# Rebalanced interleaving of projection and graph matmul groups, with layer-norm work and rstd rescheduled, in a raw five-engine attention + GCN kernel

A Trainium2 kernel in raw Bass, reviewed for correctness before it was run.

## The reference

~~~python
import numpy as np
import jax
import jax.numpy as jnp
def _softmax(x, axis=-1):
    return jax.nn.softmax(x, axis=axis)
def _gelu(x):
    return jax.nn.gelu(x, approximate=True)
def _silu(x):
    return jax.nn.silu(x)
def _sigmoid(x):
    return jax.nn.sigmoid(x)
def _layernorm(x, axis=-1, eps=1e-5):
    m = jnp.mean(x, axis=axis, keepdims=True)
    v = jnp.var(x, axis=axis, keepdims=True)
    return (x - m) / jnp.sqrt(v + eps)
def _scatter_add(tgt, idx, src, axis=0):
    return tgt.at[idx].add(src)
def _segment_sum(src, seg, n):
    return jax.ops.segment_sum(src, seg, n)
kernel_name = 'mk_adj_preln_d2_adj_512_a17071'
def setup_inputs(seed: int = 0):
    np.random.seed(seed)
    _w = jnp.asarray
    def _rec_inputs():
        import jax
        import jax.numpy as jnp
        _gk = jax.random.key(seed)
        x = -0.0002928 + 1 * jax.random.normal(jax.random.fold_in(_gk, 1), (32, 512, 512), jnp.float32)
        _a = jax.random.bernoulli(jax.random.fold_in(_gk, 2), 0.015625, (512, 512))
        _a = jnp.logical_or(_a, jnp.eye(512, dtype=bool))
        _af = _a.astype(jnp.float32)
        adj = _af
        return x, adj
    x, adj = _rec_inputs()
    def _L0_gnn_setup():
        import jax, jax.numpy as jnp
        import numpy as np
        B, N, D = (4, 2048, 512)
        H, HD = (8, 64)
        key = jax.random.key(seed)
        ks = jax.random.split(key, 6)
        x = jax.random.normal(ks[0], (B, N, D), dtype=jnp.float32)
        adj = (jax.random.uniform(ks[1], (N, N)) < 0.1).astype(jnp.float32)
        adj = jnp.maximum(adj, jnp.eye(N, dtype=jnp.float32))
        s = 0.02
        Wq = jax.random.normal(ks[2], (D, H * HD), dtype=jnp.float32) * s
        Wk = jax.random.normal(ks[3], (D, H * HD), dtype=jnp.float32) * s
        Wv = jax.random.normal(ks[4], (D, H * HD), dtype=jnp.float32) * s
        bq = jnp.zeros((H * HD,), dtype=jnp.float32)
        bk = jnp.zeros((H * HD,), dtype=jnp.float32)
        bv = jnp.zeros((H * HD,), dtype=jnp.float32)
        return {'x': x, 'adj': adj, 'Wq': Wq, 'bq': bq, 'Wk': Wk, 'bk': bk, 'Wv': Wv, 'bv': bv}
    _L0_gnn_all = _L0_gnn_setup()
    _L0_gnn_in = {k: v for k, v in _L0_gnn_all.items() if k in ('Wq', 'bq', 'Wk', 'bk', 'Wv', 'bv', )}
    del _L0_gnn_all
    def _L1_gnn_setup():
        import jax, jax.numpy as jnp
        import numpy as np
        B, N, F_IN, F_OUT = (16, 2048, 512, 512)
        key = jax.random.key(seed)
        k1, k2, k3 = jax.random.split(key, 3)
        x = jax.random.normal(k1, (B, N, F_IN), dtype=jnp.float32)
        adj = jax.random.uniform(k2, (N, N), dtype=jnp.float32)
        bound = np.sqrt(6.0 / F_OUT)
        weight = jax.random.uniform(k3, (F_IN, F_OUT), dtype=jnp.float32, minval=-bound, maxval=bound)
        bias = jnp.zeros((F_OUT,), dtype=jnp.float32)
        return {'x': x, 'adj': adj, 'weight': weight, 'bias': bias}
    _L1_gnn_all = _L1_gnn_setup()
    _L1_gnn_in = {k: v for k, v in _L1_gnn_all.items() if k in ('weight', 'bias', )}
    del _L1_gnn_all
    return {
        "x": x,
        "adj": adj,
        "L0_gnn_Wq": _L0_gnn_in["Wq"],
        "L0_gnn_bq": _L0_gnn_in["bq"],
        "L0_gnn_Wk": _L0_gnn_in["Wk"],
        "L0_gnn_bk": _L0_gnn_in["bk"],
        "L0_gnn_Wv": _L0_gnn_in["Wv"],
        "L0_gnn_bv": _L0_gnn_in["bv"],
        "L1_gnn_weight": _L1_gnn_in["weight"],
        "L1_gnn_bias": _L1_gnn_in["bias"],
    }
def reference(x, adj, L0_gnn_Wq, L0_gnn_bq, L0_gnn_Wk, L0_gnn_bk, L0_gnn_Wv, L0_gnn_bv, L1_gnn_weight, L1_gnn_bias):
    import jax
    import jax.numpy as jnp
    def _L0_gnn_ref(x, adj, Wq, bq, Wk, bk, Wv, bv):
        import jax, jax.numpy as jnp
        import numpy as np
        B, N, D = (4, 2048, 512)
        H, HD = (8, 64)
        b, n, _ = x.shape
        q = (x @ Wq + bq).reshape(b, n, H, HD)
        k = (x @ Wk + bk).reshape(b, n, H, HD)
        v = (x @ Wv + bv).reshape(b, n, H, HD)
        scores = jnp.einsum('bihd,bjhd->bhij', q, k) / jnp.sqrt(jnp.float32(HD))
        mask = jnp.where(adj == 0, jnp.float32(-1000000000.0), jnp.float32(0.0))
        scores = scores + mask[None, None, :, :]
        weights = jax.nn.softmax(scores, axis=-1)
        out = jnp.einsum('bhij,bjhd->bihd', weights, v)
        return out.reshape(b, n, H * HD)
    def _L1_gnn_ref(x, adj, weight, bias):
        import jax, jax.numpy as jnp
        import numpy as np
        B, N, F_IN, F_OUT = (16, 2048, 512, 512)
        deg = adj.sum(axis=1)
        deg_inv_sqrt = jnp.where(deg > 0, jax.lax.rsqrt(deg), 0.0)
        norm_adj = adj * deg_inv_sqrt[:, None] * deg_inv_sqrt[None, :]
        support = jnp.einsum('bni,io->bno', x, weight)
        output = jnp.einsum('nm,bmo->bno', norm_adj, support)
        return output + bias
    h = jnp.maximum(_layernorm(x, axis=-1), 0.0)
    x = x + _L0_gnn_ref(h, adj, L0_gnn_Wq, L0_gnn_bq, L0_gnn_Wk, L0_gnn_bk, L0_gnn_Wv, L0_gnn_bv)
    h = jnp.maximum(_layernorm(x, axis=-1), 0.0)
    x = x + _L1_gnn_ref(h, adj, L1_gnn_weight, L1_gnn_bias)
    return x
_drawn_inputs = setup_inputs
def setup_inputs(seed=0):
    import zlib
    import numpy as np
    out = dict(_drawn_inputs(seed))
    spreads = {'L0_gnn_bq': (0.0, 0.8),
     'L0_gnn_bk': (0.0, 0.8),
     'L0_gnn_bv': (0.0, 0.1),
     'L1_gnn_bias': (0.0, 0.1)}
    factors = {'L0_gnn_Wq': 8.0, 'L0_gnn_Wk': 8.0}
    for name, (base, spread) in spreads.items():
        noise = np.random.default_rng([zlib.crc32(name.encode()), seed]).standard_normal(out[name].shape)
        drawn = base * np.exp(spread * noise) if base else spread * noise
        out[name] = jnp.asarray(drawn.astype(out[name].dtype))
    for name, factor in factors.items():
        out[name] = (out[name] * factor).astype(out[name].dtype)
    return out
~~~

## The kernel before

This version passed the check below.

~~~python
from contextlib import ExitStack
import concourse.bass as bass
from concourse import mybir
BATCH, TOK, DIM = 32, 512, 512
HEADS, HD = 8, 64
P = 128
TB = TOK // P
CB = DIM // P
PAIRS = HEADS // 2
GB = HEADS * TB
EPS = 1e-5
HI, LO = 0, 1
TERMS = ((HI, HI), (HI, LO), (LO, HI))
SCALE = HD ** -0.5
MASKED = 1e9
F32 = mybir.dt.float32
F32R = mybir.dt.float32r
ALU = mybir.AluOpType
ACT = mybir.ActivationFunctionType
AX_X = mybir.AxisListType.X
PLAN = (
    (("K", 1, 0), ("Q", 1, 0), ("V", 2, 0)),
    (("K", 2, 0), ("Q", 2, 0)),
    (("V", 3, 0), ("G", 0, -1)),
    (("K", 3, 0), ("Q", 3, 0), ("X", 0, 1), ("G", 1, -1)),
    (("X", 1, 1), ("G", 2, -1), ("X", 2, 1), ("G", 3, -1), ("X", 3, 1)),
    (("L", 0, -1), ("K", 0, 1), ("Q", 0, 1)),
    (("L", 1, -1), ("L", 2, -1)),
    (("L", 3, -1), ("V", 0, 1), ("V", 1, 1)),
)
BEFORE = tuple(("X", c, 0) for c in range(CB)) + tuple(("A", m, 0) for m in range(TB)) + (
    ("K", 0, 0), ("Q", 0, 0), ("V", 0, 0), ("V", 1, 0))
AFTER = tuple(("G", i, -1) for i in range(CB)) + tuple(("L", n, -1) for n in range(TB))
def parts(group):
    return (None,) if group[0] in "XA" else tuple(range(4))
def quarters(first, last):
    run = [("V", 0, 0), ("V", 1, 0)]
    out = []
    for step in PLAN:
        mine = []
        for g in step:
            if (first and g[2] < 0) or (last and g[2] > 0):
                continue
            mine += [(g, len(run) % 2, run[-2], c, c == parts(g)[-1]) for c in parts(g)]
            run.append(g)
        out.append([mine[q * len(mine) // TB:(q + 1) * len(mine) // TB] for q in range(TB)])
    return out
def ended_before(todo, h, q, first):
    if (h, q) == (0, 0):
        return [] if first else [(("V", 1, 0), 1, None, 3, True)]
    return (todo[h][q - 1] if q else todo[h - 1][TB - 1])[-1:]
def ended_within(todo, h, q):
    return todo[h][q][:-1]
def straight(names, before):
    run = list(before)
    out = []
    for g in names:
        out += [(g, len(run) % 2, run[-2], c, c == parts(g)[-1]) for c in parts(g)]
        run.append(g)
    return out
def gnn_layers(nc, x, adj, wq, bq, wk, bk, wv, bv, w1, b1, out):
    with ExitStack() as ctx:
        def sb(name, shape, dt=F32):
            return ctx.enter_context(nc.sbuf_tensor(name, shape, dt))
        def bank(name):
            return ctx.enter_context(nc.psum_tensor(name, [P, 512], F32))
        def sem(name):
            return ctx.enter_context(nc.semaphore(name))
        WK = sb("WK", [P, 2, CB, DIM], F32R)
        WQ = sb("WQ", [P, 2, CB, DIM], F32R)
        WV = sb("WV", [P, 2, CB, DIM], F32R)
        W1 = sb("W1", [P, 2, CB, DIM], F32R)
        AT = sb("AT", [P, 2, TB, TOK], F32R)
        mask = sb("mask", [P, TB, TOK])
        bv_rows = sb("bv_rows", [P, DIM])
        b1_rows = sb("b1_rows", [P, DIM])
        bk_cols = sb("bk_cols", [P, PAIRS])
        bq_cols = sb("bq_cols", [P, PAIRS])
        ident = sb("ident", [P, P])
        hn = sb("hn", [P, TB, DIM])
        hT = sb("hT", [P, 2, CB, TOK], F32R)
        QS = sb("QS", [P, 2, 2, TOK], F32R)
        KS = sb("KS", [P, 2, 2, 2, TOK], F32R)
        VS = sb("VS", [P, TB, HEADS, 2, HD], F32R)
        probs = sb("probs", [P, 2, TB, TOK])
        PT = sb("PT", [P, TB, 2, TOK], F32R)
        osum = sb("osum", [P, TB, P])
        acc = sb("acc", [P, TB, DIM])
        res = sb("res", [P, TB, DIM])
        H1 = sb("H1", [P, 2, CB, TB, P], F32R)
        nmin = sb("nmin", [P, HEADS, TB])
        sums = sb("sums", [P, HEADS, TB])
        half = sb("half", [P, TB])
        deg = sb("deg", [P, TB])
        dpos = sb("dpos", [P, TB])
        dis = sb("dis", [P, TB])
        ln = [dict(stats=sb(f"stats{n}", [P, TB, 6]), mv=sb(f"mv{n}", [P, TB, 2]),
                   var=sb(f"var{n}", [P, TB]), rstd=sb(f"rstd{n}", [P, TB])) for n in range(2)]
        score_bank = [bank(f"score_bank{i}") for i in range(2)]
        turn_bank = [bank(f"turn_bank{i}") for i in range(2)]
        group_bank = [bank(f"group_bank{i}") for i in range(2)]
        o_bank = [bank(f"o_bank{i}") for i in range(2)]
        x_loaded, acc_loaded = sem("x_loaded"), sem("acc_loaded")
        adj_loaded, cols_loaded, rows_loaded = sem("adj_loaded"), sem("cols_loaded"), sem("rows_loaded")
        wk_loaded, wq_loaded, wv_loaded, w1_loaded = (sem(f"w{n}_loaded") for n in "kqv1")
        k_doubled = sem("k_doubled")
        res_free = sem("res_free")
        consts_ready, ident_ready, w_hi, w_split = sem("consts_ready"), sem("ident_ready"), sem("w_hi"), sem("w_split")
        w_scaled, bq_scaled = sem("w_scaled"), sem("bq_scaled")
        deg_step, deg_pow, dis_ready, adj_scaled, mask_ready = (
            sem(n) for n in ("deg_step", "deg_pow", "dis_ready", "adj_scaled", "mask_ready"))
        psum_ready = {k: sem(f"{k}_psum") for k in "XAKQVGL"}
        hi_ready = {k: sem(f"{k}_hi") for k in "XAKQVG"}
        done = {k: sem(f"{k}_done") for k in "XAKQVGL"}
        dve_gate = sem("dve_gate")
        stats_done = [sem(f"stats_done{n}") for n in range(2)]
        moments_done = [sem(f"moments_done{n}") for n in range(2)]
        var_done = [sem(f"var_done{n}") for n in range(2)]
        rstd_done = [sem(f"rstd_done{n}") for n in range(2)]
        normed = [sem(f"normed{n}") for n in range(2)]
        h1_hi, h1_done = sem("h1_hi"), sem("h1_done")
        scores_ready, masked, exp_done = sem("scores_ready"), sem("masked"), sem("exp_done")
        turned, pt_hi, pt_done, pv_done = sem("turned"), sem("pt_hi"), sem("pt_done"), sem("pv_done")
        o_lower, o_done = sem("o_lower"), sem("o_done")
        o_turned, rsums_done, att_done, att_added = sem("o_turned"), sem("rsums_done"), sem("att_done"), sem("att_added")
        acc_biased, res_ready = sem("acc_biased"), sem("res_ready")
        def need(eng, s, count):
            if not isinstance(count, int) or count > 0:
                eng.wait_ge(s, count)
        def nth(group, b):
            kind, i, db = group
            return 4 * (b + db) + i + 1
        x_rows = x.rearrange("b (t p) d -> b p t d", p=P)
        out_rows = out.rearrange("b (t p) d -> b p t d", p=P)
        block = ctx.enter_context(nc.Block())
        @block.sync
        def _(sp):
            sp.dma_start(hn[:], x_rows[0]).then_inc(x_loaded, 16)
            sp.dma_start(probs[:, 0], wk.rearrange("(c p) n -> p c n", p=P)).then_inc(wk_loaded, 16)
            sp.dma_start(probs[:, 1], wq.rearrange("(c p) n -> p c n", p=P)).then_inc(wq_loaded, 16)
            sp.dma_start(bk_cols[:], bk.rearrange("(c p) -> p c", p=P), allow_slow_non_contiguous=True).then_inc(cols_loaded, 16)
            sp.dma_start(bq_cols[:], bq.rearrange("(c p) -> p c", p=P), allow_slow_non_contiguous=True).then_inc(cols_loaded, 16)
            sp.dma_start(mask[:], adj.rearrange("(t p) n -> p t n", p=P)).then_inc(adj_loaded, 16)
            sp.dma_start(acc[:], wv.rearrange("(c p) n -> p c n", p=P)).then_inc(wv_loaded, 16)
            sp.dma_start(res[:], w1.rearrange("(c p) n -> p c n", p=P)).then_inc(w1_loaded, 16)
            sp.dma_start(bv_rows[:], bv.partition_broadcast(P)).then_inc(rows_loaded, 16)
            sp.dma_start(b1_rows[:], b1.partition_broadcast(P)).then_inc(res_free, 16)
            def double_k(b, p):
                sp.wait_ge(done["K"], 4 * b + p + 1)
                sp.dma_start(KS[HD:P, p % 2, 0].bitcast(F32), KS[0:HD, p % 2, 0].bitcast(F32)).then_inc(k_doubled, 16)
                sp.dma_start(KS[0:HD, p % 2, 1].bitcast(F32), KS[HD:P, p % 2, 1].bitcast(F32)).then_inc(k_doubled, 16)
            def load_acc(b):
                need(sp, h1_done, TB * b)
                sp.dma_start(acc[:], x_rows[b]).then_inc(acc_loaded, 16)
            def store(b):
                for n in range(TB):
                    sp.wait_ge(done["L"], 4 * b + n + 1)
                    sp.dma_start(out_rows[b, :, n], res[:, n]).then_inc(res_free, 16)
            def batch(b, first=False, last=False):
                if not last:
                    sp.wait_ge(psum_ready["X"], CB * (b + 1))
                    sp.dma_start(hn[:], x_rows[b + 1]).then_inc(x_loaded, 16)
                double_k(b, 1)
                double_k(b, 2)
                if not first:
                    load_acc(b)
                double_k(b, 3)
                if not last:
                    double_k(b + 1, 0)
                if not first:
                    store(b - 1)
            sp.wait_ge(w_split, 3)
            load_acc(0)
            double_k(0, 0)
            batch(0, first=True)
            with sp.Fori(1, BATCH - 1) as b:
                batch(b)
            batch(BATCH - 1, last=True)
            store(BATCH - 1)
            sp.wait_ge(res_free, 16 + 16 * TB * BATCH)
        @block.tensor
        def _(pe):
            def product(psum, wide, moving, c, stop, cols=slice(0, 512)):
                for n, (l, r) in enumerate(TERMS):
                    mm = nc.tensor.matmul(psum[:, cols], wide(l), moving(r),
                                          start=(c == 0 and n == 0), stop=(stop and n == 2))
                return mm
            def piece(group, bank, before, c, ends, b):
                kind, i, db = group
                psum = group_bank[bank]
                if not c:
                    if before is not None:
                        pe.wait_ge(done[before[0]], nth(before, b))
                    if kind in "KQV":
                        pe.wait_ge(done["X"], CB * (b + db + 1))
                    elif kind == "X":
                        pe.wait_ge(normed[0], TB * (b + db + 1))
                    elif kind == "A":
                        pe.wait_ge(adj_scaled, 1)
                    elif kind == "G":
                        pe.wait_ge(h1_done, TB * (b + db + 1))
                    elif kind == "L":
                        pe.wait_ge(done["G"], CB * (b + db + 1))
                if kind in "KQ":
                    w = WK if kind == "K" else WQ
                    mm = product(psum, lambda s: w[:, s, c, P * i:P * i + P], lambda s: hT[:, s, c], c, ends)
                elif kind == "V":
                    j = 2 * (i % 2) + c // 2
                    cols = slice(256 * (c // 2), 256 * (c // 2) + 256)
                    for k in (2 * (c % 2), 2 * (c % 2) + 1):
                        mm = product(psum, lambda s: hT[:, s, k, P * j:P * j + P],
                                     lambda s: WV[:, s, k, 256 * (i // 2):256 * (i // 2) + 256], k, k == CB - 1, cols)
                elif kind == "G":
                    mm = product(psum, lambda s: H1[:, s, i, c], lambda s: AT[:, s, c], c, ends)
                elif kind == "L":
                    mm = product(psum, lambda s: H1[:, s, c, i], lambda s: W1[:, s, c], c, ends)
                else:
                    src = hn if kind == "X" else res
                    for t in range(TB):
                        mm = nc.tensor.transpose(psum[:, P * t:P * t + P], src[:, t, P * i:P * i + P], ident[:])
                if ends:
                    mm.then_inc(psum_ready[kind], 1)
            def scores(b, h, i):
                g, pair = GB * b + TB * h + i, h // 2
                if i == 0 and h % 2 == 0:
                    pe.wait_ge(done["Q"], PAIRS * b + pair + 1)
                    pe.wait_ge(k_doubled, 32 * (PAIRS * b + pair + 1))
                need(pe, exp_done, g - 1)
                for s in (HI, LO):
                    mm = nc.tensor.matmul(score_bank[i % 2][:], QS[:, pair % 2, h % 2, P * i:P * i + P],
                                          KS[:, pair % 2, h % 2, s], start=(s == HI), stop=(s == LO))
                mm.then_inc(scores_ready, 1)
            def turn(b, h, j):
                k = GB * b + TB * h + j
                if j == 0:
                    pe.wait_ge(exp_done, GB * b + TB * (h + 1))
                need(pe, pt_done, k - 1)
                for i in range(TB):
                    mm = nc.tensor.transpose(turn_bank[j % 2][:, P * i:P * i + P],
                                             probs[:, h % 2, i, P * j:P * j + P], ident[:])
                mm.then_inc(turned, 1)
            def weigh(b, h, j):
                k = GB * b + TB * h + j
                if j == 0:
                    if h % 2 == 0:
                        need(pe, o_done, HEADS * b + h - 1)
                    else:
                        need(pe, att_done, PAIRS * b + h // 2)
                    if h % 4 == 0:
                        pe.wait_ge(done["V"], 4 * b + 2 * (h // 4) + 2)
                pe.wait_ge(pt_done, k + 1)
                for s in (HI, LO):
                    mm = nc.tensor.matmul(o_bank[h % 2][:], VS[:, j, h].rearrange("p s d -> p (s d)"), PT[:, j, s],
                                          start=(j == 0 and s == HI), stop=(j == TB - 1 and s == LO))
                mm.then_inc(pv_done, 1)
            def turn_out(b, p):
                pe.wait_ge(o_done, HEADS * b + 2 * p + 2)
                for i in range(TB):
                    mm = nc.tensor.transpose(o_bank[1][:, P * i:P * i + P], osum[:, i], ident[:])
                mm.then_inc(o_turned, 1)
            def batch(b, first=False, last=False):
                todo = quarters(first, last)
                for h in range(HEADS):
                    for q in range(TB):
                        if h + 1 < HEADS:
                            scores(b, h + 1, q)
                        elif not last:
                            scores(b + 1, 0, q)
                        for part in todo[h][q]:
                            piece(*part, b)
                        turn(b, h, q)
                        if q > 1:
                            weigh(b, h, q - 2)
                        elif h > 0:
                            weigh(b, h - 1, q + 2)
                        elif not first:
                            weigh(b - 1, HEADS - 1, q + 2)
                        if q == 3 and h % 2 == 0:
                            if h > 0:
                                turn_out(b, h // 2 - 1)
                            elif not first:
                                turn_out(b - 1, PAIRS - 1)
            pe.wait_ge(ident_ready, 1)
            for part in straight(BEFORE, (None, None)):
                if part[0] in (("K", 0, 0), ("Q", 0, 0), ("V", 0, 0)):
                    pe.wait_ge(w_split, {"K": 1, "Q": 2, "V": 3}[part[0][0]])
                piece(*part, 0)
            for q in range(TB):
                scores(0, 0, q)
            pe.wait_ge(w_split, 4)
            pe.wait_ge(done["A"], TB)
            batch(0, first=True)
            with pe.Fori(1, BATCH - 1) as b:
                batch(b)
            batch(BATCH - 1, last=True)
            weigh(BATCH - 1, HEADS - 1, TB - 2)
            weigh(BATCH - 1, HEADS - 1, TB - 1)
            turn_out(BATCH - 1, PAIRS - 1)
            for part in straight(AFTER, (("L", 2, -2), ("L", 3, -2))):
                piece(*part, BATCH)
        @block.scalar
        def _(act):
            def split_hi(w, raw, s, count):
                act.wait_ge(s, count)
                nc.scalar.copy(w[:, HI], raw).then_inc(w_hi, 1)
            def group_hi(group, bank, before, c, ends, b):
                kind, i, db = group
                psum = group_bank[bank]
                if kind == "L" or not ends:
                    return
                act.wait_ge(psum_ready[kind], nth(group, b))
                if kind in "KQ":
                    need(act, scores_ready, 2 * TB * (PAIRS * (b + db) + i - 1))
                    for e in range(2):
                        rows = slice(HD * e, HD * e + HD)
                        to = KS[rows, i % 2, e, HI] if kind == "K" else QS[rows, i % 2, e]
                        cols = bk_cols if kind == "K" else bq_cols
                        last = nc.scalar.activation(to, psum[rows, :], ACT.Identity, bias=cols[rows, i:i + 1])
                elif kind == "V":
                    need(act, pv_done, GB * (b + db - 1) + GB // 2 * (i // 2 + 1))
                    j, h = 2 * (i % 2), HEADS // 2 * (i // 2)
                    last = nc.scalar.copy(VS[:, j:j + 2, h:h + 4, HI],
                                          psum[:].rearrange("p (j h d) -> p j h d", j=2, d=HD))
                elif kind == "X":
                    last = nc.scalar.activation(hT[:, HI, i], psum[:], ACT.Relu)
                elif kind == "G":
                    last = nc.scalar.copy(H1[:, HI, i].rearrange("p t n -> p (t n)"), psum[:])
                elif kind == "A":
                    last = nc.scalar.mul(AT[:, HI, i], psum[:], dis[:, i:i + 1])
                last.then_inc(hi_ready[kind], 1)
            def exponent(b, h, i):
                g = GB * b + TB * h + i
                act.wait_ge(masked, g + 1)
                if i == 0:
                    need(act, turned, TB * (HEADS * b + h - 1))
                nc.scalar.activation(probs[:, h % 2, i], score_bank[i % 2][:], ACT.Exp, scale=-1.0,
                                     bias=nmin[:, h, i:i + 1], accum_out=sums[:, h, i:i + 1]).then_inc(exp_done, 1)
            def pt_hi_part(b, h, j):
                k = GB * b + TB * h + j
                act.wait_ge(turned, k + 1)
                need(act, pv_done, k - 3)
                nc.scalar.copy(PT[:, j, HI], turn_bank[j % 2][:]).then_inc(pt_hi, 1)
            def o_lower_half(b, h):
                act.wait_ge(pv_done, GB * b + TB * (h + 1))
                need(act, att_added, PAIRS * b + h // 2)
                rows = slice(HD * (h % 2), HD * (h % 2) + HD)
                nc.scalar.copy(osum[rows].rearrange("p i n -> p (i n)"), o_bank[h % 2][HD:P, :]).then_inc(o_lower, 1)
            def h1_hi_part(b, t):
                act.wait_ge(normed[1], TB * b + t + 1)
                nc.scalar.activation(H1[:, HI, :, t], acc[:, t].rearrange("p (c n) -> p c n", n=P),
                                     ACT.Relu).then_inc(h1_hi, 1)
            def batch(b, first=False, last=False):
                todo = quarters(first, last)
                for h in range(HEADS):
                    for q in range(TB):
                        if q == 2:
                            if h > 0:
                                o_lower_half(b, h - 1)
                            elif not first:
                                o_lower_half(b - 1, HEADS - 1)
                        if q > 0:
                            pt_hi_part(b, h, q - 1)
                        elif h > 0:
                            pt_hi_part(b, h - 1, TB - 1)
                        elif not first:
                            pt_hi_part(b - 1, HEADS - 1, TB - 1)
                        for part in ended_before(todo, h, q, first):
                            group_hi(*part, b)
                        if h + 1 < HEADS:
                            exponent(b, h + 1, q)
                        elif not last:
                            exponent(b + 1, 0, q)
                        for part in ended_within(todo, h, q):
                            group_hi(*part, b)
                        if not first and (h, q) == (2, 0):
                            h1_hi_part(b - 1, 0)
                            h1_hi_part(b - 1, 1)
                        if not first and (h, q) == (2, 1):
                            h1_hi_part(b - 1, 2)
                            h1_hi_part(b - 1, 3)
            split_hi(WK, probs[:, 0], wk_loaded, 16)
            split_hi(WQ, probs[:, 1], w_scaled, 1)
            split_hi(WV, acc[:], wv_loaded, 16)
            split_hi(W1, res[:], w1_loaded, 16)
            act.wait_ge(bq_scaled, 1)
            act.wait_ge(cols_loaded, 32)
            act.wait_ge(dis_ready, 1)
            for part in straight(BEFORE, (None, None)):
                group_hi(*part, 0)
            act.wait_ge(w_split, 2)
            for q in range(TB):
                exponent(0, 0, q)
            batch(0, first=True)
            with act.Fori(1, BATCH - 1) as b:
                batch(b)
            batch(BATCH - 1, last=True)
            pt_hi_part(BATCH - 1, HEADS - 1, TB - 1)
            o_lower_half(BATCH - 1, HEADS - 1)
            for t in range(TB):
                h1_hi_part(BATCH - 1, t)
            for part in straight(AFTER, (("L", 2, -2), ("L", 3, -2))):
                group_hi(*part, BATCH)
        @block.vector
        def _(dve):
            def split_lo(w, raw, count):
                dve.wait_ge(w_hi, count)
                nc.vector.tensor_tensor(w[:, LO], raw, w[:, HI].bitcast(F32), ALU.subtract).then_inc(w_split, 1)
            def group_lo(group, bank, before, c, ends, b):
                kind, i, db = group
                psum = group_bank[bank]
                if not ends:
                    return
                if kind == "L":
                    dve.wait_ge(psum_ready["L"], nth(group, b))
                    last = nc.vector.tensor_tensor(res[:, i], psum[:], res[:, i], ALU.add)
                else:
                    dve.wait_ge(hi_ready[kind], nth(group, b))
                if kind in "KQ":
                    for e in range(2):
                        rows, other = slice(HD * e, HD * e + HD), slice(HD * (1 - e), HD * (1 - e) + HD)
                        hi = KS[rows, i % 2, e, HI] if kind == "K" else QS[rows, i % 2, e]
                        lo = KS[rows, i % 2, e, LO] if kind == "K" else QS[other, i % 2, e]
                        cols = bk_cols if kind == "K" else bq_cols
                        last = nc.vector.scalar_tensor_tensor(lo, psum[rows, :], cols[rows, i:i + 1],
                                                              hi.bitcast(F32), ALU.add, ALU.subtract)
                elif kind == "V":
                    j, h = 2 * (i % 2), HEADS // 2 * (i // 2)
                    last = nc.vector.tensor_tensor(VS[:, j:j + 2, h:h + 4, LO],
                                                   psum[:].rearrange("p (j h d) -> p j h d", j=2, d=HD),
                                                   VS[:, j:j + 2, h:h + 4, HI].bitcast(F32), ALU.subtract)
                elif kind == "X":
                    last = nc.vector.scalar_tensor_tensor(hT[:, LO, i], psum[:], 0.0, hT[:, HI, i].bitcast(F32),
                                                          ALU.max, ALU.subtract)
                elif kind == "G":
                    last = nc.vector.tensor_tensor(H1[:, LO, i].rearrange("p t n -> p (t n)"), psum[:],
                                                   H1[:, HI, i].rearrange("p t n -> p (t n)").bitcast(F32),
                                                   ALU.subtract)
                elif kind == "A":
                    last = nc.vector.scalar_tensor_tensor(AT[:, LO, i], psum[:], dis[:, i:i + 1],
                                                          AT[:, HI, i].bitcast(F32), ALU.mult, ALU.subtract)
                last.then_inc(done[kind], 1)
            def mask_scores(b, h, i):
                dve.wait_ge(scores_ready, GB * b + TB * h + i + 1)
                nc.vector.sem_inc(dve_gate, 1)
                nc.vector.tensor_tensor_reduce(score_bank[i % 2][:], score_bank[i % 2][:], mask[:, i], 1.0, 3.4e38,
                                               ALU.add, ALU.min, nmin[:, h, i:i + 1]).then_inc(masked, 1)
            def pt_lo_part(b, h, j):
                dve.wait_ge(pt_hi, GB * b + TB * h + j + 1)
                nc.vector.tensor_tensor(PT[:, j, LO], turn_bank[j % 2][:], PT[:, j, HI].bitcast(F32),
                                        ALU.subtract).then_inc(pt_done, 1)
            def o_add(b, h):
                dve.wait_ge(o_lower, HEADS * b + h + 1)
                rows = slice(HD * (h % 2), HD * (h % 2) + HD)
                both = osum[rows].rearrange("p i n -> p (i n)")
                nc.vector.tensor_tensor(both, o_bank[h % 2][0:HD, :], both, ALU.add).then_inc(o_done, 1)
            def invert_sums(b, p):
                dve.wait_ge(exp_done, 2 * TB * (PAIRS * b + p + 1))
                nc.vector.reciprocal(sums[:, 2 * p:2 * p + 2], sums[:, 2 * p:2 * p + 2]).then_inc(rsums_done, 1)
            def normalise_out(b, p):
                dve.wait_ge(rsums_done, PAIRS * b + p + 1)
                dve.wait_ge(o_turned, PAIRS * b + p + 1)
                nc.vector.tensor_tensor(
                    osum[:].rearrange("p i (h d) -> p i h d", d=HD),
                    o_bank[1][:].rearrange("p (i h d) -> p i h d", i=TB, d=HD),
                    sums[:, 2 * p:2 * p + 2].rearrange("p h i -> p i h").unsqueeze(3).to_broadcast([P, TB, 2, HD]),
                    ALU.mult).then_inc(att_done, 1)
            def ln_stats(n, b, src, t):
                nc.vector.bn_stats(ln[n]["stats"][:, t], src[:, t]).then_inc(stats_done[n], 1)
            def ln_moments(n, b):
                for t in range(TB):
                    if t == 0:
                        dve.wait_ge(stats_done[n], TB * (b + 1))
                        nc.vector.sem_inc(dve_gate, 1)
                    nc.vector.bn_aggr(ln[n]["mv"][:, t], ln[n]["stats"][:, t]).then_inc(moments_done[n], 1)
                dve.wait_ge(moments_done[n], TB * (b + 1))
                nc.vector.tensor_scalar(ln[n]["var"][:], ln[n]["mv"][:, :, 1], EPS, None, ALU.add).then_inc(var_done[n], 1)
            def ln_apply(n, b, src):
                dve.wait_ge(rstd_done[n], b + 1)
                for t in range(TB):
                    nc.vector.tensor_scalar(src[:, t], src[:, t], ln[n]["mv"][:, t, 0:1], ln[n]["rstd"][:, t:t + 1],
                                            ALU.subtract, ALU.mult).then_inc(normed[n], 1)
            def h1_lo_part(b, t):
                dve.wait_ge(h1_hi, TB * b + t + 1)
                nc.vector.scalar_tensor_tensor(H1[:, LO, :, t], acc[:, t].rearrange("p (c n) -> p c n", n=P), 0.0,
                                               H1[:, HI, :, t].bitcast(F32), ALU.max, ALU.subtract).then_inc(h1_done, 1)
            def batch(b, first=False, last=False):
                todo = quarters(first, last)
                for h in range(HEADS):
                    for q in range(TB):
                        if h + 1 < HEADS:
                            mask_scores(b, h + 1, q)
                        elif not last:
                            mask_scores(b + 1, 0, q)
                        if q > 0:
                            pt_lo_part(b, h, q - 1)
                        elif h > 0:
                            pt_lo_part(b, h - 1, TB - 1)
                        elif not first:
                            pt_lo_part(b - 1, HEADS - 1, TB - 1)
                        if q == 2:
                            if h > 0:
                                o_add(b, h - 1)
                            elif not first:
                                o_add(b - 1, HEADS - 1)
                        if h % 2 == 1 and (h > 1 or not first):
                            bb, p = (b, h // 2 - 1) if h > 1 else (b - 1, PAIRS - 1)
                            if q == 0:
                                invert_sums(bb, p)
                                normalise_out(bb, p)
                        for part in ended_before(todo, h, q, first):
                            group_lo(*part, b)
                        for part in ended_within(todo, h, q):
                            group_lo(*part, b)
                        if not first:
                            ln_x1(b - 1, h, q)
                        if not last:
                            ln_x(b + 1, h, q)
            def ln_x1(b, h, q):
                if (h, q) == (1, 1):
                    dve.wait_ge(att_added, PAIRS * (b + 1))
                    for t in range(TB):
                        ln_stats(1, b, acc, t)
                if (h, q) == (1, 2):
                    ln_moments(1, b)
                if (h, q) == (1, 3):
                    dve.wait_ge(res_ready, b + 1)
                    ln_apply(1, b, acc)
                if (h, q) == (2, 0):
                    h1_lo_part(b, 0)
                    h1_lo_part(b, 1)
                if (h, q) == (2, 1):
                    h1_lo_part(b, 2)
                    h1_lo_part(b, 3)
            def ln_x(b, h, q):
                if (h, q) == (0, 0):
                    dve.wait_ge(x_loaded, 16 * (b + 1))
                if h == 0:
                    ln_stats(0, b, hn, q)
                if (h, q) == (1, 0):
                    ln_moments(0, b)
                if (h, q) == (3, 0):
                    ln_apply(0, b, hn)
            nc.vector.memset(half[:], -0.5).then_inc(consts_ready, 1)
            dve.wait_ge(x_loaded, 16)
            for t in range(TB):
                ln_stats(0, 0, hn, t)
            ln_moments(0, 0)
            dve.wait_ge(wq_loaded, 16)
            nc.vector.tensor_scalar(probs[:, 1], probs[:, 1], -SCALE, None, ALU.mult).then_inc(w_scaled, 1)
            dve.wait_ge(cols_loaded, 32)
            nc.vector.tensor_scalar(bq_cols[:], bq_cols[:], -SCALE, None, ALU.mult).then_inc(bq_scaled, 1)
            dve.wait_ge(adj_loaded, 16)
            nc.vector.tensor_reduce(deg[:], mask[:], AX_X, ALU.add).then_inc(deg_step, 1)
            dve.wait_ge(deg_step, 1)
            nc.vector.tensor_scalar(dpos[:], deg[:], 0.0, None, ALU.is_gt).then_inc(deg_step, 1)
            dve.wait_ge(deg_step, 2)
            nc.vector.tensor_scalar(deg[:], deg[:], 1.1754944e-38, None, ALU.max).then_inc(deg_step, 1)
            ln_apply(0, 0, hn)
            split_lo(WK, probs[:, 0], 1)
            split_lo(WQ, probs[:, 1], 2)
            split_lo(WV, acc[:], 3)
            split_lo(W1, res[:], 4)
            dve.wait_ge(deg_pow, 1)
            nc.vector.tensor_tensor(dis[:], dis[:], dpos[:], ALU.mult).then_inc(dis_ready, 1)
            dve.wait_ge(dis_ready, 1)
            dve.wait_ge(w_split, 4)
            for t in range(TB):
                last = nc.vector.tensor_scalar(res[:, t], mask[:, t], dis[:, t:t + 1], None, ALU.mult)
            last.then_inc(adj_scaled, 1)
            dve.wait_ge(adj_scaled, 1)
            nc.vector.tensor_scalar(mask[:], mask[:], 0.0, MASKED, ALU.is_equal, ALU.mult).then_inc(mask_ready, 1)
            for part in straight(BEFORE, (None, None)):
                group_lo(*part, 0)
            dve.wait_ge(mask_ready, 1)
            for q in range(TB):
                mask_scores(0, 0, q)
            batch(0, first=True)
            with dve.Fori(1, BATCH - 1) as b:
                batch(b)
            batch(BATCH - 1, last=True)
            group_lo(("L", 3, -1), 1, None, 3, True, BATCH - 1)
            pt_lo_part(BATCH - 1, HEADS - 1, TB - 1)
            o_add(BATCH - 1, HEADS - 1)
            invert_sums(BATCH - 1, PAIRS - 1)
            normalise_out(BATCH - 1, PAIRS - 1)
            dve.wait_ge(att_added, PAIRS * BATCH)
            for t in range(TB):
                ln_stats(1, BATCH - 1, acc, t)
            ln_moments(1, BATCH - 1)
            dve.wait_ge(res_ready, BATCH)
            ln_apply(1, BATCH - 1, acc)
            for t in range(TB):
                h1_lo_part(BATCH - 1, t)
            for part in straight(AFTER, (("L", 2, -2), ("L", 3, -2))):
                group_lo(*part, BATCH)
        @block.gpsimd
        def _(pool):
            def rstd(n, b):
                pool.wait_ge(var_done[n], b + 1)
                nc.gpsimd.tensor_tensor(ln[n]["rstd"][:], ln[n]["var"][:], half[:], ALU.pow).then_inc(rstd_done[n], 1)
            def add_bv(b):
                pool.wait_ge(acc_loaded, 16 * (b + 1))
                nc.gpsimd.tensor_tensor(acc[:], acc[:], bv_rows[:].unsqueeze(1).to_broadcast([P, TB, DIM]),
                                        ALU.add).then_inc(acc_biased, 1)
            def add_attention(b, p):
                pool.wait_ge(att_done, PAIRS * b + p + 1)
                if p == 0:
                    pool.wait_ge(acc_biased, b + 1)
                cols = slice(P * p, P * p + P)
                nc.gpsimd.tensor_tensor(acc[:, :, cols], acc[:, :, cols], osum[:], ALU.add).then_inc(att_added, 1)
            def add_bias(b):
                pool.wait_ge(att_added, PAIRS * (b + 1))
                pool.wait_ge(res_free, 16 + 16 * TB * b)
                nc.gpsimd.tensor_tensor(res[:], acc[:], b1_rows[:].unsqueeze(1).to_broadcast([P, TB, DIM]),
                                        ALU.add).then_inc(res_ready, 1)
            def batch(b, first=False, last=False):
                if not first:
                    add_attention(b - 1, PAIRS - 1)
                    add_bias(b - 1)
                    rstd(1, b - 1)
                    add_bv(b)
                add_attention(b, 0)
                if not last:
                    rstd(0, b + 1)
                add_attention(b, 1)
                add_attention(b, 2)
            nc.gpsimd.memset(ident[:], 0.0).then_inc(consts_ready, 1)
            pool.wait_ge(consts_ready, 2)
            nc.gpsimd.affine_select(out=ident[:], in_=ident[:], compare_op=ALU.not_equal, fill=1.0, base=0,
                                    pattern=[[-1, P]], channel_multiplier=1).then_inc(ident_ready, 1)
            rstd(0, 0)
            pool.wait_ge(deg_step, 3)
            nc.gpsimd.tensor_tensor(dis[:], deg[:], half[:], ALU.pow).then_inc(deg_pow, 1)
            pool.wait_ge(rows_loaded, 16)
            add_bv(0)
            batch(0, first=True)
            with pool.Fori(1, BATCH - 1) as b:
                batch(b)
            batch(BATCH - 1, last=True)
            add_attention(BATCH - 1, PAIRS - 1)
            add_bias(BATCH - 1)
            rstd(1, BATCH - 1)
_INS = ['x', 'adj', 'L0_gnn_Wq', 'L0_gnn_bq', 'L0_gnn_Wk', 'L0_gnn_bk', 'L0_gnn_Wv', 'L0_gnn_bv',
        'L1_gnn_weight', 'L1_gnn_bias']
def kernel(**inputs):
    import numpy as _np
    import concourse.bacc as _bacc
    from concourse import mybir as _mybir
    from concourse.bass_utils import run_bass_kernel_spmd as _run
    nc = _bacc.Bacc("TRN2", target_bir_lowering=False, num_devices=1, dynamic_dma_scratch_size=512)
    arrays, args = {}, []
    for name in _INS:
        a = _np.ascontiguousarray(inputs[name])
        arrays[f"in_{name}_dram"] = a
        args.append(nc.dram_tensor(f"in_{name}_dram", a.shape, _mybir.dt.from_np(a.dtype), kind="ExternalInput").ap())
    out = nc.dram_tensor("out_dram", (BATCH, TOK, DIM), _mybir.dt.float32, kind="ExternalOutput").ap()
    gnn_layers(nc, *args, out)
    r = _run(nc, [arrays], core_ids=[0])
    return r.results[0]["out_dram"]
~~~

## The change

The change spreads the side matmul groups evenly over the 32 quarter-steps of a batch: a flat `ORDER` is cut by `PARTS` into two or three pieces each. A filtered-out group leaves a hole, so the remaining pieces keep their positions. ACT and DVE evacuate a finished group before the turn-bank copies, so its bank returns to PE sooner. The second layer norm's statistics and the applies of both are split over more quarters, and the Pool engine computes the next batch's rstd first.

~~~diff
--- before.py
+++ after.py
@@ -17,35 +17,33 @@
 F32R = mybir.dt.float32r
 ALU = mybir.AluOpType
 ACT = mybir.ActivationFunctionType
 AX_X = mybir.AxisListType.X
-PLAN = (
-    (("K", 1, 0), ("Q", 1, 0), ("V", 2, 0)),
-    (("K", 2, 0), ("Q", 2, 0)),
-    (("V", 3, 0), ("G", 0, -1)),
-    (("K", 3, 0), ("Q", 3, 0), ("X", 0, 1), ("G", 1, -1)),
-    (("X", 1, 1), ("G", 2, -1), ("X", 2, 1), ("G", 3, -1), ("X", 3, 1)),
-    (("L", 0, -1), ("K", 0, 1), ("Q", 0, 1)),
-    (("L", 1, -1), ("L", 2, -1)),
-    (("L", 3, -1), ("V", 0, 1), ("V", 1, 1)),
+ORDER = (
+    ("K", 1, 0), ("Q", 1, 0), ("V", 2, 0), ("K", 2, 0), ("Q", 2, 0), ("V", 3, 0), ("K", 3, 0),
+    ("G", 0, -1), ("Q", 3, 0), ("X", 0, 1), ("G", 1, -1), ("X", 1, 1), ("G", 2, -1), ("X", 2, 1),
+    ("G", 3, -1), ("X", 3, 1), ("L", 0, -1), ("K", 0, 1), ("Q", 0, 1),
+    ("L", 1, -1), ("L", 2, -1), ("L", 3, -1), ("V", 0, 1), ("V", 1, 1),
 )
+PARTS = (3, 3, 3, 2, 3, 2, 3, 2, 3, 2, 3, 2, 3, 3, 2, 3,
+         2, 3, 2, 3, 3, 3, 2, 3, 3, 2, 3, 3, 2, 3, 3, 2)
 BEFORE = tuple(("X", c, 0) for c in range(CB)) + tuple(("A", m, 0) for m in range(TB)) + (
     ("K", 0, 0), ("Q", 0, 0), ("V", 0, 0), ("V", 1, 0))
 AFTER = tuple(("G", i, -1) for i in range(CB)) + tuple(("L", n, -1) for n in range(TB))
 def parts(group):
     return (None,) if group[0] in "XA" else tuple(range(4))
 def quarters(first, last):
     run = [("V", 0, 0), ("V", 1, 0)]
-    out = []
-    for step in PLAN:
-        mine = []
-        for g in step:
-            if (first and g[2] < 0) or (last and g[2] > 0):
-                continue
-            mine += [(g, len(run) % 2, run[-2], c, c == parts(g)[-1]) for c in parts(g)]
+    flat = []
+    for g in ORDER:
+        there = not (first and g[2] < 0) and not (last and g[2] > 0)
+        flat += [(g, len(run) % 2, run[-2], c, c == parts(g)[-1]) if there else None for c in parts(g)]
+        if there:
             run.append(g)
-        out.append([mine[q * len(mine) // TB:(q + 1) * len(mine) // TB] for q in range(TB)])
-    return out
+    assert len(flat) == sum(PARTS) and len(PARTS) == HEADS * TB
+    starts = [sum(PARTS[:n]) for n in range(len(PARTS) + 1)]
+    mine = [[x for x in flat[starts[n]:starts[n + 1]] if x] for n in range(len(PARTS))]
+    return [mine[TB * h:TB * h + TB] for h in range(HEADS)]
 def ended_before(todo, h, q, first):
     if (h, q) == (0, 0):
         return [] if first else [(("V", 1, 0), 1, None, 3, True)]
     return (todo[h][q - 1] if q else todo[h - 1][TB - 1])[-1:]
@@ -357,16 +355,16 @@
                             if h > 0:
                                 o_lower_half(b, h - 1)
                             elif not first:
                                 o_lower_half(b - 1, HEADS - 1)
+                        for part in ended_before(todo, h, q, first):
+                            group_hi(*part, b)
                         if q > 0:
                             pt_hi_part(b, h, q - 1)
                         elif h > 0:
                             pt_hi_part(b, h - 1, TB - 1)
                         elif not first:
                             pt_hi_part(b - 1, HEADS - 1, TB - 1)
-                        for part in ended_before(todo, h, q, first):
-                            group_hi(*part, b)
                         if h + 1 < HEADS:
                             exponent(b, h + 1, q)
                         elif not last:
                             exponent(b + 1, 0, q)
@@ -473,13 +471,13 @@
                         nc.vector.sem_inc(dve_gate, 1)
                     nc.vector.bn_aggr(ln[n]["mv"][:, t], ln[n]["stats"][:, t]).then_inc(moments_done[n], 1)
                 dve.wait_ge(moments_done[n], TB * (b + 1))
                 nc.vector.tensor_scalar(ln[n]["var"][:], ln[n]["mv"][:, :, 1], EPS, None, ALU.add).then_inc(var_done[n], 1)
-            def ln_apply(n, b, src):
-                dve.wait_ge(rstd_done[n], b + 1)
-                for t in range(TB):
-                    nc.vector.tensor_scalar(src[:, t], src[:, t], ln[n]["mv"][:, t, 0:1], ln[n]["rstd"][:, t:t + 1],
-                                            ALU.subtract, ALU.mult).then_inc(normed[n], 1)
+            def ln_apply(n, b, src, t):
+                if t == 0:
+                    dve.wait_ge(rstd_done[n], b + 1)
+                nc.vector.tensor_scalar(src[:, t], src[:, t], ln[n]["mv"][:, t, 0:1], ln[n]["rstd"][:, t:t + 1],
+                                        ALU.subtract, ALU.mult).then_inc(normed[n], 1)
             def h1_lo_part(b, t):
                 dve.wait_ge(h1_hi, TB * b + t + 1)
                 nc.vector.scalar_tensor_tensor(H1[:, LO, :, t], acc[:, t].rearrange("p (c n) -> p c n", n=P), 0.0,
                                                H1[:, HI, :, t].bitcast(F32), ALU.max, ALU.subtract).then_inc(h1_done, 1)
@@ -490,8 +488,10 @@
                         if h + 1 < HEADS:
                             mask_scores(b, h + 1, q)
                         elif not last:
                             mask_scores(b + 1, 0, q)
+                        for part in ended_before(todo, h, q, first):
+                            group_lo(*part, b)
                         if q > 0:
                             pt_lo_part(b, h, q - 1)
                         elif h > 0:
                             pt_lo_part(b, h - 1, TB - 1)
@@ -506,10 +506,8 @@
                             bb, p = (b, h // 2 - 1) if h > 1 else (b - 1, PAIRS - 1)
                             if q == 0:
                                 invert_sums(bb, p)
                                 normalise_out(bb, p)
-                        for part in ended_before(todo, h, q, first):
-                            group_lo(*part, b)
                         for part in ended_within(todo, h, q):
                             group_lo(*part, b)
                         if not first:
                             ln_x1(b - 1, h, q)
@@ -517,30 +515,42 @@
                             ln_x(b + 1, h, q)
             def ln_x1(b, h, q):
                 if (h, q) == (1, 1):
                     dve.wait_ge(att_added, PAIRS * (b + 1))
-                    for t in range(TB):
-                        ln_stats(1, b, acc, t)
+                    ln_stats(1, b, acc, 0)
+                    ln_stats(1, b, acc, 1)
                 if (h, q) == (1, 2):
+                    ln_stats(1, b, acc, 2)
+                    ln_stats(1, b, acc, 3)
                     ln_moments(1, b)
                 if (h, q) == (1, 3):
                     dve.wait_ge(res_ready, b + 1)
-                    ln_apply(1, b, acc)
+                    ln_apply(1, b, acc, 0)
+                    ln_apply(1, b, acc, 1)
                 if (h, q) == (2, 0):
+                    ln_apply(1, b, acc, 2)
+                    ln_apply(1, b, acc, 3)
                     h1_lo_part(b, 0)
                     h1_lo_part(b, 1)
                 if (h, q) == (2, 1):
                     h1_lo_part(b, 2)
                     h1_lo_part(b, 3)
             def ln_x(b, h, q):
-                if (h, q) == (0, 0):
+                if (h, q) == (0, 1):
                     dve.wait_ge(x_loaded, 16 * (b + 1))
-                if h == 0:
-                    ln_stats(0, b, hn, q)
-                if (h, q) == (1, 0):
+                    ln_stats(0, b, hn, 0)
+                    ln_stats(0, b, hn, 1)
+                if (h, q) == (0, 2):
+                    ln_stats(0, b, hn, 2)
+                    ln_stats(0, b, hn, 3)
+                if (h, q) == (0, 3):
                     ln_moments(0, b)
-                if (h, q) == (3, 0):
-                    ln_apply(0, b, hn)
+                if (h, q) == (2, 2):
+                    ln_apply(0, b, hn, 0)
+                    ln_apply(0, b, hn, 1)
+                if (h, q) == (2, 3):
+                    ln_apply(0, b, hn, 2)
+                    ln_apply(0, b, hn, 3)
             nc.vector.memset(half[:], -0.5).then_inc(consts_ready, 1)
             dve.wait_ge(x_loaded, 16)
             for t in range(TB):
                 ln_stats(0, 0, hn, t)
@@ -554,9 +564,10 @@
             dve.wait_ge(deg_step, 1)
             nc.vector.tensor_scalar(dpos[:], deg[:], 0.0, None, ALU.is_gt).then_inc(deg_step, 1)
             dve.wait_ge(deg_step, 2)
             nc.vector.tensor_scalar(deg[:], deg[:], 1.1754944e-38, None, ALU.max).then_inc(deg_step, 1)
-            ln_apply(0, 0, hn)
+            for t in range(TB):
+                ln_apply(0, 0, hn, t)
             split_lo(WK, probs[:, 0], 1)
             split_lo(WQ, probs[:, 1], 2)
             split_lo(WV, acc[:], 3)
             split_lo(W1, res[:], 4)
@@ -577,9 +588,8 @@
             batch(0, first=True)
             with dve.Fori(1, BATCH - 1) as b:
                 batch(b)
             batch(BATCH - 1, last=True)
-            group_lo(("L", 3, -1), 1, None, 3, True, BATCH - 1)
             pt_lo_part(BATCH - 1, HEADS - 1, TB - 1)
             o_add(BATCH - 1, HEADS - 1)
             invert_sums(BATCH - 1, PAIRS - 1)
             normalise_out(BATCH - 1, PAIRS - 1)
@@ -587,9 +597,10 @@
             for t in range(TB):
                 ln_stats(1, BATCH - 1, acc, t)
             ln_moments(1, BATCH - 1)
             dve.wait_ge(res_ready, BATCH)
-            ln_apply(1, BATCH - 1, acc)
+            for t in range(TB):
+                ln_apply(1, BATCH - 1, acc, t)
             for t in range(TB):
                 h1_lo_part(BATCH - 1, t)
             for part in straight(AFTER, (("L", 2, -2), ("L", 3, -2))):
                 group_lo(*part, BATCH)
@@ -613,16 +624,16 @@
                 pool.wait_ge(res_free, 16 + 16 * TB * b)
                 nc.gpsimd.tensor_tensor(res[:], acc[:], b1_rows[:].unsqueeze(1).to_broadcast([P, TB, DIM]),
                                         ALU.add).then_inc(res_ready, 1)
             def batch(b, first=False, last=False):
+                if not last:
+                    rstd(0, b + 1)
                 if not first:
                     add_attention(b - 1, PAIRS - 1)
                     add_bias(b - 1)
                     rstd(1, b - 1)
                     add_bv(b)
                 add_attention(b, 0)
-                if not last:
-                    rstd(0, b + 1)
                 add_attention(b, 1)
                 add_attention(b, 2)
             nc.gpsimd.memset(ident[:], 0.0).then_inc(consts_ready, 1)
             pool.wait_ge(consts_ready, 2)
~~~

## The check

The check is the build for the chip, then a run in the instruction-level simulator with its race detector on. The run must end, and the outputs must be finite and agree with the reference within bounds. The ways it can end:

A. it passes
B. a data race: two accesses to the same memory (SBUF, PSUM or DRAM) that nothing orders, a PSUM bank conflict among them
C. a semaphore race: a wait that different increments can meet, or an increment or clear that is not ordered with a wait and can change what the wait sees
D. deadlock or hang: instructions wait on each other for ever, whether the build finds the cycle, the simulator stops, or the run times out
E. NaN or inf turns up in an output or on the way
F. wrong values: finite, but they differ from the reference by more than the check allows
G. a read of memory that was never written or still holds another tile's data, or an access out of bounds
H. the build refuses the kernel: no space, an operand or instruction that the hardware rules do not allow, or a check of the builder such as low-precision accumulation
I. the chip stops the program with an error

## The review, before the run

**Piece table.** Twenty four-part groups plus four X parts give 84. `PARTS` sums to 42 + 42 = 84 over 32 entries, so the assert holds. Middle batches run 24 groups, and the first and last run 16. Bank parity therefore returns to 0 with V0 in bank 0 and V1 in bank 1, as `run = [("V", 0, 0), ("V", 1, 0)]` assumes. In the last batch L2 is in bank 0 and L3 in bank 1, which matches the seed of `AFTER`.

**The removed tail `group_lo(("L", 3, -1), ...)`.** L3 holds flat slots 72–75 and ends as the last piece of (7,0). DVE therefore drains it through `ended_before` at (7,1). In the last batch the lists from (7,1) on are empty, so nothing is dropped and nothing is counted twice. For middle batches the last slot is V1 part 3, which is what the (0,0) case hard-codes.

**PE waits on `done[before]`.** Every group starts in a later quarter than the one where DVE drains the earlier user of its bank, or just after it.
- K3 starts (2,1); Q2 drains (1,3).
- G0 starts (2,2); V3 drains (2,1).
- X0 is at (3,1); G0 drains (3,0).
- G1 starts (3,2); Q3 drains (3,1).
- L0 starts (5,0); G3 drains (4,3).
- V1' starts (7,2); L3 drains (7,1).
- Next Q1 starts (0,1); V1 drains (0,0).

The filtered first and last orders also hold.

**Least trusted place: K3 moved into head 2.** Its last part is slot 27, so ACT drains it inside (2,2) and waits `scores_ready` ≥ 8(4b+2). That count includes `scores(3,3)`, which PE issues at the start of (2,3).
- To get there PE needs `exp_done` ≥ 32b+14, from ACT (2,1).
- It needs `pt_done` ≥ 32b+9, from DVE (2,1).
- It needs `h1_done` ≥ 4b for G0, from DVE (2,1).
- It needs `o_done` ≥ 8b+1, from DVE (1,2).

None of these lies behind the K3 drain, so it only stalls. `turn_out` at (2,3) needs `o_add(1)`, which DVE issues before its own K3 wait. In the first batch K3 drains at (2,3), also after those scores. The KS and QS slot is therefore protected without a cycle.

**Evacuation order.** ACT and DVE process ends in the same sequence. Moving `ended_before` ahead of the PT copies adds waits on pieces, and for K and Q on scores, that PE issues before that quarter's `turn`. The V waits on `pv_done` are met by `weigh` calls at least a quarter earlier.

**Buffers reused.**
- hT: Q3 (32–35) still precedes X0 (36) on PE, and ACT waits `psum_ready["X"]`.
- H1: the next write comes after ACT waited for V1, or for `turned` in the tail. Both follow L3 on PE.
- hn: the reload waits `psum_ready["X"]`.
- acc: the reload waits `h1_done`.
- PSUM banks keep the PE, ACT, DVE handoff by semaphore.

**Layer norm.** Statistics at (0,1) and (0,2) feed `ln_moments` at (0,3), which waits `stats_done`. Applies run at (2,2) and (2,3), and X at (3,1) waits for all four `normed[0]` increments. For the second norm, applies 0–1 at (1,3) precede ACT's first two `h1_hi_part` calls. Applies 2–3 at (2,0) precede DVE's wait on `h1_hi`. Only t = 0 waits for rstd, and the later ones follow in program order. The bn_aggr gate is kept.

**Pool.** `rstd(0, b + 1)` now waits first, for DVE (0,3). `add_attention(b - 1, PAIRS - 1)` needs att_done from DVE (1,0), which is later, so Pool delays nobody into a cycle. ACT needs that att_added at (1,2) and DVE at (1,1). The old rstd's readers finished a batch earlier.

**Numerics, space, operands.** Arithmetic, shapes and allocations are unchanged.

Chances: A 91%, B 3%, C 1%, D 3%, E 0.5%, F 1%, G 0.2%, H 0.2%, I 0.1%.
Forecast: A

## The result

The version failed with a semaphore race.

~~~text
SemaphoreRace: SP (I-76) increments semaphore 109:k_doubled from 96 to 112 and is not ordered after PE (I-605)'s wait for it >= 96, which can be met by SP (I-73) (incremented it to 80), SP (I-74) (incremented it to 96) and also by SP (I-74) (incremented it to 96) and this update: on hardware the wait may pass after either.
~~~

## The repair

A later version passed the same check. Against the failing version:

~~~diff
--- before.py
+++ after.py
@@ -101,7 +101,7 @@
         x_loaded, acc_loaded = sem("x_loaded"), sem("acc_loaded")
         adj_loaded, cols_loaded, rows_loaded = sem("adj_loaded"), sem("cols_loaded"), sem("rows_loaded")
         wk_loaded, wq_loaded, wv_loaded, w1_loaded = (sem(f"w{n}_loaded") for n in "kqv1")
-        k_doubled = sem("k_doubled")
+        k_doubled = [sem(f"k_doubled{i}") for i in range(2)]
         res_free = sem("res_free")
         consts_ready, ident_ready, w_hi, w_split = sem("consts_ready"), sem("ident_ready"), sem("w_hi"), sem("w_split")
         w_scaled, bq_scaled = sem("w_scaled"), sem("bq_scaled")
@@ -145,8 +145,8 @@
             sp.dma_start(b1_rows[:], b1.partition_broadcast(P)).then_inc(res_free, 16)
             def double_k(b, p):
                 sp.wait_ge(done["K"], 4 * b + p + 1)
-                sp.dma_start(KS[HD:P, p % 2, 0].bitcast(F32), KS[0:HD, p % 2, 0].bitcast(F32)).then_inc(k_doubled, 16)
-                sp.dma_start(KS[0:HD, p % 2, 1].bitcast(F32), KS[HD:P, p % 2, 1].bitcast(F32)).then_inc(k_doubled, 16)
+                sp.dma_start(KS[HD:P, p % 2, 0].bitcast(F32), KS[0:HD, p % 2, 0].bitcast(F32)).then_inc(k_doubled[p % 2], 16)
+                sp.dma_start(KS[0:HD, p % 2, 1].bitcast(F32), KS[HD:P, p % 2, 1].bitcast(F32)).then_inc(k_doubled[p % 2], 16)
             def load_acc(b):
                 need(sp, h1_done, TB * b)
                 sp.dma_start(acc[:], x_rows[b]).then_inc(acc_loaded, 16)
@@ -222,7 +222,7 @@
                 g, pair = GB * b + TB * h + i, h // 2
                 if i == 0 and h % 2 == 0:
                     pe.wait_ge(done["Q"], PAIRS * b + pair + 1)
-                    pe.wait_ge(k_doubled, 32 * (PAIRS * b + pair + 1))
+                    pe.wait_ge(k_doubled[pair % 2], 32 * (PAIRS // 2 * b + pair // 2 + 1))
                 need(pe, exp_done, g - 1)
                 for s in (HI, LO):
                     mm = nc.tensor.matmul(score_bank[i % 2][:], QS[:, pair % 2, h % 2, P * i:P * i + P],
~~~

## Why

**Values.** `double_k` raises the single semaphore `k_doubled` twice by 16 for each pair. In batch 0, pair 0 takes it to 32, pair 1 to 64, pair 2 to 80 and 96, and pair 3 to 112 and 128. The steps to 80 and 96 in the message are the two DMAs of `double_k(0, 2)`, and the step from 96 to 112 is the first DMA of `double_k(0, 3)`. The PE wait is `pe.wait_ge(k_doubled, 32 * (PAIRS * b + pair + 1))`. It equals 96 only for b = 0 and pair 2, so it belongs to `scores(0, 4, 0)`, issued at the start of quarter (3,0).

**What releases the next increment.** SP issues `double_k(0, 3)` after `sp.wait_ge(done["K"], 4 * b + p + 1)`, here `done["K"]` ≥ 4. It does not wait for the pair 2 DMAs to land, nor for PE to have passed its wait for them.

**Before the change.** `PLAN` placed K3 in head 3. In each quarter PE issues `scores(b, h + 1, q)` before its pieces, so K3's first matmul came after the wait for 96 in PE's own program order. `done["K"]` = 4 needs those matmuls, so the increment to 112 was ordered after the wait. No line states this rule; the position of K3 supplied it.

**After the change.** In `ORDER`, K3 holds flat slots 24–27. `PARTS` gives (2,1) slots 24–25 and (2,2) slots 26–28, so PE finishes K3 before (3,0). In the first batch DVE drains it at (2,3). ACT's guard for K3 is `scores_ready` ≥ 2·4·(4·0+3−1) = 16. That is met by `scores(0, 3, 3)`, issued at (2,3), still ahead of the wait at (3,0). SP can therefore add 16 before PE reaches its wait, or while the pair 2 DMAs are in flight. The value 96 no longer proves that pair 2 has landed, which is what the tool reports.

**Only K3 crossed its guard.** The guards stand at (1,0), (3,0), (5,0) and (7,0). K2 starts in (1,0) after the scores, K0 of the next batch starts in (5,1), and the next K1 starts in (0,0), after (7,0). The same count applies to K3 in every batch, though the message shows only batch 0.

**The repair.** It makes `k_doubled` two semaphores indexed by `p % 2`, raises the one for the pair's parity, and waits for `32 * (PAIRS // 2 * b + pair // 2 + 1)`. The declaration, both increments and the wait all have to change together, and nothing else in the repair does anything.

For pair 2 of batch 0 the wait becomes 64 on semaphore 0. `double_k(0, 3)` raises semaphore 1 and cannot help meet it. The next increment of semaphore 0 is `double_k(1, 0)`, which needs K0 of the next batch, started on PE at (5,1), after (3,0).

On semaphore 1, the pair 1 wait at (1,0) precedes K3 at (2,1), and the pair 3 wait at (5,0) precedes the next batch's K1. The pair 0 wait at (7,0) precedes the next batch's K2. No wait on `k_doubled` can now be met with a later pair's increments, so this is a cure and not a silenced check.

The reordered bank drains, the split layer-norm steps and the earlier `rstd` have no part in the message and are untouched by the repair. Moving K3 back behind `scores(b, 4, 0)` should also restore the order (not run).

**Not settled.** No run shown says whether pair 2's copies were ever still in flight when pair 3's began.

## On a chip

It can do harm in principle: the page "DMA: Bandwidth & Descriptors" of the Trainium skill says a DMA's 16 counts come from engines that finish independently, and that a later DMA on the same semaphore can fill the count before an earlier one has landed, so PE could read stale halves of pair 2's `KS`. It needs the pair 2 copies to be still in flight when pair 3's are issued; by the code K2 drains at (1,2) and K3 at (2,3) in batch 0, so the window is likely rare. No chip run is shown.

## The review in hindsight

The review picked the right place, "K3 moved into head 2", but asked only two questions there: is there a cycle, and is the KS slot overwritten early. It closed with "None of these lies behind the K3 drain, so it only stalls" and "The KS and QS slot is therefore protected without a cycle."

The other consumer of K3's completion, SP's `double_k`, was never followed, and `k_doubled` does not appear in the review. It was assumed unchecked that the count stays unambiguous when a group moves earlier.

The review's own quarter numbers, with the place of the wait in `scores`, were enough. K3 is drained by (2,3) at the latest. The wait `32 * (PAIRS * b + pair + 1)` for pair 2 stands at (3,0), and in batch 0 the only wait SP makes between pair 2's copies and the next increment is on `done["K"]`. Comparing those two positions, as was done for the bank handoffs, shows that the increment to 112 is not ordered after the wait for 96. C was given 1%.

## What to carry to other kernels

When a producer is moved earlier in a schedule, follow its completion through every engine that acts on it, DMA issuers included, and not just its buffer. For each semaphore raised by successive DMAs, check that the next increment is ordered after the wait for the previous total, or after the landing of the DMAs which that wait counts, and ask whether that order rested only on program position. Where two such DMAs may be in flight together, give each buffer slot its own semaphore, as this repair does and as the Trainium skill's "DMA: Bandwidth & Descriptors" advises, then make the same check on each of those semaphores.
